# A change to a kernel

A Trainium2 kernel in raw Bass. Each change is traced through the code before it is run; then its result is given, and at the end why.

## The kernel

This version passes the check below. Parts that the changes do not touch are left out, as marked.

~~~python
from contextlib import ExitStack
import concourse.bass as bass
from concourse import mybir
P = 128
TOP = 2
RING = 3
LEAD = 1.6
ALU = mybir.AluOpType
ACT = mybir.ActivationFunctionType
F32 = mybir.dt.float32
F32R = mybir.dt.float32r
AX = mybir.AxisListType
LN_EPS = 1e-5
def key_units(chunks):
    return [list(range(c, min(c + 2, chunks))) for c in range(0, chunks, 2)]
COST = {"max": 1.0, "v": 1.2, "turn": 2.4, "g": 2.4, "shift": 1.2, "y": 1.0, "yt": 4.0, "xt": 1.5, "sums": 4.5,
        "router": 2.0, "wrow": 1.0, "v0": 0.0, "stats": 2.0, "normal": 1.0,
        "xn": 2.4, "rank": 5.0}
def plan(batches, pairs, chunks, heads_per_pair, tiles, blocks, halves):
    units = key_units(chunks)
    n_units = len(units)
    turns = [("turn", b, g) for b in range(batches) for g in range((chunks + 3) // 4)]
    per_batch = len(turns) // batches
    order = [(b, p) for b in range(batches) for p in range(pairs)]
    tasks = turns[:per_batch] + [("g", 0, 0)]
    n_v0 = 0
    late = []
    for n, (b, p) in enumerate(order):
        maxima = [("max", b, p, i, t, k) for i in range(heads_per_pair) for t in range(tiles)
                  for k in range(blocks)]
        put = dict(late)
        if n == 1:
            put.update({1: ("stats", 1), 3: ("stats", 2), 5: ("normal", 1), 6: ("stats", 3), 8: ("normal", 2),
                        10: ("xn", 0), 11: ("normal", 3), 14: ("xn", 1)})
        if n + 1 < len(order):
            nb, np_ = order[n + 1]
            if np_ == 0:
                for g in range(per_batch):
                    put[5 + 2 * g] = turns[nb * per_batch + g]
            put[len(maxima) - 3] = ("g", nb, np_)
        for m, task in enumerate(maxima):
            tasks.append(task)
            if n == 0 and n_v0 < chunks:
                tasks.append(("v0", n_v0))
                n_v0 += 1
            if m in put:
                tasks.append(put[m])
        late = [(2, ("shift", b, p))]
        if n == 0 or n + 1 == len(order):
            tasks.append(("shift", b, p))
            late = []
    last_of = {t: n + 1 for n, t in enumerate(tasks)}
    start = last_of[("shift", 0, 0)]
    main, held = [], []
    for b, p in order:
        q = order[order.index((b, p)) - 1] if (b, p) != (0, 0) else None
        for u, unit in enumerate(units):
            for j, c in enumerate(unit):
                if p == 0 and b:
                    main.append(("ring", ("v", b, c)))
                main.append(("scores", (b, p, u, j)))
            held += [("values", (b, p, u, j)) for j in range(len(unit))]
            if u % 2:
                main += held[:-4]
                held = held[-4:]
            elif u == n_units - 1:
                main += held[:4]
                held = held[4:]
            if q and u == 1:
                main.append(("take", q))
            if q and u == 2:
                main.append(("ring", ("sums",) + q))
            if q and q[1] == pairs - 1 and u in (4, 5):
                main.append(("ring", (("y", "yt")[u - 4], q[0])))
            if q and q[1] == 0 and q[0] and u == 0:
                main.append(("ring", ("xt", q[0] - 1)))
            if q and q[1] == 0 and q[0] and q[0] % (batches // halves) == 0:
                h = q[0] * halves // batches - 1
                if u in (3, 4, 6):
                    main.append({3: ("ring", ("router", h)), 4: ("rank", h), 6: ("ring", ("wrow", h))}[u])
    main += held + [("take", order[-1])]
    def cost(x):
        return COST[x[1][0]] if x[0] == "ring" else COST.get(x[0], 0.0)
    steps = sum(kind in ("scores", "values") for kind, _ in main)
    spread = steps * (batches * pairs - LEAD) / (batches * pairs)
    total = sum(COST[t[0]] for t in tasks[start:]) + sum(cost(x) for x in main)
    def event(task):
        return (task[0], task[1]) if task[0] in ("v0", "stats", "normal") else ("ring", task)
    out, done, step, spent, last = [event(t) for t in tasks[:start]], start, 0, 0.0, None
    for x in main:
        kind, w = x
        if kind in ("scores", "values"):
            step += 1
        if kind == "scores" or kind == "values" and last != "values":
            need = last_of[("shift", w[0], w[1])] if kind == "scores" else 0
            while done < len(tasks) and (done < need or spent + COST[tasks[done][0]] / 2 < total * step / spread):
                out.append(event(tasks[done]))
                spent += COST[tasks[done][0]]
                done += 1
        out.append(x)
        spent += cost(x)
        last = kind
    return out
def plan_experts(experts, chunks, halves, last_pair):
    b = last_pair[0]
    between = {0: [("ring", ("sums",) + last_pair)],
               1: [("ring", ("y", b))], 2: [("ring", ("yt", b))], 4: [("ring", ("xt", b))],
               5: [("ring", ("router", halves - 1))], 6: [("rank", halves - 1)],
               7: [("ring", ("wrow", halves - 1))]}
    out, n, done = [], 0, []
    for h in range(halves):
        for turn, e in enumerate([experts] + list(range(experts))):
            if e < experts:
                out.append(("ring", ("spread", h, e)))
            new = list(range(n, n + chunks))
            out += [("first", i) for i in new]
            out += [("weigh", i) for i in new if e < experts]
            out += [("second", i) for i in done]
            if h and turn == 0:
                out.append(("out", h - 1))
            if h and turn == 1:
                out.append(("back", h - 1))
            if h == 0:
                out += between.get(turn, [])
            done, n = new, n + chunks
    return out + [("second", i) for i in done] + [("out", halves - 1), ("back", halves - 1)]
def build(nc, x, ctx_768, Wq, Wk, Wv, Wo, bo, router_w, router_b, sw1, sb1, sw2, sb2, rw1, rb1, rw2, rb2, out):
    B, S, D = x.shape
    L, C = ctx_768.shape[1:]
    INNER = Wq.shape[1]
    E, _, H = rw1.shape
    DH = 64
    HEADS = INNER // DH
    PAIRS = HEADS // 2
    T = S // P
    NT = B * T
    FULL = L // P
    REST = L - FULL * P
    CH = FULL + 1
    UNITS = key_units(CH)
    NU = len(UNITS)
    ROWC = C
    BLOCKS = 4
    BW = -(-L // BLOCKS)
    BW += BW % 2
    SCALE = float(DH) ** -0.5
    NE = E + 1
    HK = H // P
    HALF = 512
    NHALF = B * S // HALF
    TH = HALF // P
    WLO = 32
    assert D == P and 2 * DH == P and 0 < REST <= P and C + 1 <= P
    steps = plan(B, PAIRS, CH, 2, T, BLOCKS, NHALF) + plan_experts(E, HK, NHALF, (B - 1, PAIRS - 1))
    ring_no = {w: k for k, w in enumerate(w for kind, w in steps if kind == "ring")}
    def turn_columns(g):
        return 4 * g * P, min(4 * g * P + 4 * P, L)
    def unit_no(b, p, u):
        return (b * PAIRS + p) * NU + u
    with ExitStack() as ctx:
        def sb(name, shape, dt=F32):
            return ctx.enter_context(nc.sbuf_tensor(name, shape, dt))
        def sem(name):
            return ctx.enter_context(nc.semaphore(name))
# ... lines 165 to 187 left out
        m_hi, m_lo = m_all[:, 0], m_all[:, 1]
        wo_sb = sb("wo_sb", [P, PAIRS, D])
        maxes = sb("maxes", [P, 2, 2 * T, BLOCKS])
        neg_max = sb("neg_max", [P, 2, 2 * T, C + 1])
        probs = sb("probs", [P, 4, 2, 2 * S])
        wv_sb = probs[0:C, 2, 0, :]
        wqT = probs[:, 3, 0, :].rearrange("p (c d) -> p c d", c=PAIRS)
# ... lines 195 to 197 left out
        ones = sb("ones", [P, DH])
# ... lines 199 to 213 left out
        b2_rows = sb("b2_rows", [P, D])
        select = sb("select", [P, E], F32R)
        selectf = sb("selectf", [P, E])
        before = sb("before", [P, E, E])
# ... lines 218 to 225 left out
        rank = sb("rank", [P, TH, E])
        weight = sb("weight", [P, TH, E])
        wrow = early[:].rearrange("p a b -> p (a b)").rearrange("p (t r) -> p t r", t=NT)
# ... lines 229 to 234 left out
        ps = ctx.enter_context(nc.psum_tensor("ps", [P, 8, 512], F32))
        def s_bank(n, c):
            return ps[:, 2 * (n % 2) + c, :]
        def ring(k):
            return ps[:, 4 + k % RING, :]
        o_bank = ps[:, 4 + RING, 0:S]
        HB = 3
        def out_bank(h):
            return ps[:, (7, 3)[h % 2], :]
        s_wqk, s_x0, s_x, s_wv = sem("loaded_wqk"), sem("loaded_x0"), sem("loaded_x"), sem("loaded_wv")
# ... lines 245 to 247 left out
        pool_done = sem("pool_done")
# ... lines 249 to 252 left out
        dve_done = sem("dve_done")
        setup_filled = sem("setup_filled")
        setup_taken = sem("setup_taken")
# ... lines 256 to 258 left out
        ring_taken = sem("ring_taken")
# ... lines 260 to 277 left out
        NI = len(items)
# ... lines 279 to 282 left out
        LAST_UNIT = B * PAIRS * NU
        assert (LAST_UNIT - 1) % 4 == 3
        @block.sync
        def _(sp):
            sp.dma_start(wq_sb[:], Wq).then_inc(s_wqk, 16)
            sp.dma_start(wk_sb[:], Wk).then_inc(s_wqk, 16)
            for b in range(B):
                if b >= 2:
                    sp.wait_ge(ring_taken, ring_no[("turn", b - 2, (CH + 3) // 4 - 1)] + 1)
                sp.dma_start(ctx_raw[:, b % 2, 0:FULL, :],
                             ctx_768[b, 0:FULL * P].rearrange("(p j) d -> p j d", j=FULL)).then_inc(s_ctx[b], 16)
                sp.dma_start(ctx_raw[0:REST, b % 2, FULL, :], ctx_768[b, FULL * P:L]).then_inc(s_ctx[b], 16)
                if b == 0:
                    sp.dma_start(wv_sb, Wv).then_inc(s_wv, 16)
                    sp.dma_start(w1_sb[:, 0:E], rw1.rearrange("e d h -> d e h")).then_inc(s_w1, 16)
                    sp.dma_start(w1_sb[:, E], sw1).then_inc(s_w1, 16)
                    sp.dma_start(rw_sb[:], router_w).then_inc(s_rw, 16)
                    sp.dma_start(rb_sb[:], router_b.rearrange("(o e) -> o e", o=1).to_broadcast([P, E])
                                 ).then_inc(s_rw, 16)
                    sp.dma_start(bias_rows[0:E * HK], rb1.rearrange("e (k p) -> (e k) p", p=P)).then_inc(s_bias, 16)
                    sp.dma_start(bias_rows[E * HK:NE * HK], sb1.rearrange("(k p) -> k p", p=P)).then_inc(s_bias, 16)
                    sp.dma_start(bias_rows[NE * HK:NE * HK + 1], bo.rearrange("(k p) -> k p", p=P)
                                 ).then_inc(s_bias, 16)
                if b == 1:
                    sp.dma_start(wo_sb[:], Wo.rearrange("(c p) d -> p c d", p=P)).then_inc(s_wo, 16)
                    sp.dma_start(w2_sb[:, 0:E], rw2.rearrange("e (k p) d -> p e k d", p=P)).then_inc(s_w2, 16)
                    sp.dma_start(w2_sb[:, E], sw2.rearrange("(k p) d -> p k d", p=P)).then_inc(s_w2, 16)
                    sp.wait_ge(pool_done, 3)
                    sp.dma_start(b2_rows[0:E], rb2).then_inc(s_b2, 16)
                    sp.dma_start(b2_rows[WLO:WLO + E], rb2).then_inc(s_b2, 16)
                    sp.dma_start(b2_rows[E:E + 1], sb2.rearrange("(o d) -> o d", o=1)).then_inc(s_b2, 16)
            for h in range(NHALF):
                sp.wait_ge(out_ready, h + 1)
                bb = HALF // S
                sp.dma_start(out[h * bb:(h + 1) * bb].rearrange("b (p j) d -> p b (j d)", j=T),
                             out_sb[:, h * TH:(h + 1) * TH, :].rearrange("p (b j) d -> p b (j d)", j=T)
                             ).then_inc(s_out, 16)
            sp.wait_ge(s_out, 16 * NHALF)
        @block.gpsimd
        def _(pool):
            g = nc.gpsimd
            done = [0]
            def own(ins):
                done[0] += 1
                ins.then_inc(pool_done, 1)
            def then_own(ins):
                own(ins)
                pool.wait_ge(pool_done, done[0])
            def inverse_roots(tiles, round_no):
                pool.wait_ge(var_ready, round_no)
                g.tensor_tensor(rstd[:, tiles], veps[:, tiles], neg_half[:, tiles], ALU.pow).then_inc(rstd_ready, 1)
            own(g.memset(neg_half[:], -0.5))
            then_own(g.memset(ident[:], 0.0))
            g.affine_select(out=ident[:], in_=ident[:], compare_op=ALU.not_equal, fill=1.0, base=0,
                            pattern=[[-1, P]], channel_multiplier=1).then_inc(consts_ready, 1)
            for ap, value in ((b2_rows, 0.0), (neg_max, 0.0), (ones, 1.0), (selectf, 0.0)):
                own(g.memset(ap[:], value))
            then_own(g.memset(before[:], 1.0))
            inverse_roots(slice(0, T), 1)
            pool.wait_ge(s_wv, 16)
            then_own(g.tensor_copy(wv_hi[:], wv_sb))
            g.tensor_tensor(wv_lo[:], wv_sb, wv_hi[:].bitcast(F32), ALU.subtract).then_inc(w_split, 1)
            for base in (0, -WLO):
                then_own(g.affine_select(out=selectf[:], in_=selectf[:], compare_op=ALU.not_equal, fill=1.0,
                                         base=base, pattern=[[-1, E]], channel_multiplier=1))
            g.tensor_copy(select[:], selectf[:]).then_inc(consts_ready, 1)
            g.affine_select(out=before[:], in_=before[:], compare_op=ALU.is_gt, fill=0.0, base=0,
                            pattern=[[1, E], [-1, E]], channel_multiplier=0).then_inc(consts_ready, 1)
# ... lines 351 to 354 left out
            pool.wait_ge(s_rw, 32)
            own(g.tensor_copy(w1_hi[:], w1_sb))
            then_own(g.tensor_copy(rw_hi[:], rw_sb[:]))
            g.tensor_tensor(w1_lo[:], w1_sb, w1_hi[:].bitcast(F32), ALU.subtract).then_inc(w_split, 1)
            g.tensor_tensor(rw_lo[:], rw_sb[:], rw_hi[:].bitcast(F32), ALU.subtract).then_inc(w_split, 1)
            pool.wait_ge(w_split, 3)
            for kind, w in steps:
                if kind == "stats":
                    inverse_roots(slice(w * T, w * T + T), w + 1)
                if kind == "ring" and w[0] == "yt":
                    inverse_roots(slice(w[1] * T, w[1] * T + T), B + w[1] + 1)
                if kind != "scores" or w[3]:
                    continue
                b, p, u, _ = w
                n, pair = unit_no(b, p, u), b * PAIRS + p
                acc = psum_keys[:, pair % 2]
                pool.wait_ge(probs_ready, n + 1)
# ... lines 372 to 374 left out
                if u == 1:
                    if pair >= 2:
                        pool.wait_ge(ring_filled, ring_no[("sums",) + divmod(pair - 2, PAIRS)] + 1)
                    g.tensor_tensor(acc, probs[:, (n - 1) % 4], pr, ALU.add).then_inc(summed, 1)
                elif u < NU - 1:
# ... lines 380 to 384 left out
        @block.scalar
        def _(act):
            xv = x_sb[:].rearrange("p (b j) d -> p b (j d)", j=T)
            xd = x.rearrange("b (p j) d -> p b (j d)", j=T)
            act.dma_start(xv[:, 0:1], xd[:, 0:1]).then_inc(s_x0, 16)
            act.dma_start(xv[:, 1:B], xd[:, 1:B]).then_inc(s_x, 16)
            act.wait_ge(setup_filled, 1)
            nc.scalar.copy(wqT, ps[:, 0, :].rearrange("p (c d) -> p c d", c=PAIRS)).then_inc(first_ready, 1)
            act.wait_ge(setup_filled, 2)
            nc.scalar.copy(wkT, ps[:, 1, 0:PAIRS * C].rearrange("p (c d) -> p c d", c=PAIRS)
                           ).then_inc(first_ready, 1)
            for kind, w in steps:
                if kind == "ring" and w[0] == "turn" and w[1] == 0:
                    act.wait_ge(ring_filled, ring_no[w] + 1)
                    c0, c1 = turn_columns(w[2])
                    nc.scalar.copy(ctxT_hi[0:C, 0, c0:c1], ring(ring_no[w])[0:C, 0:c1 - c0]).then_inc(turn_hi, 1)
                elif kind == "v0":
                    rows = P if w < FULL else REST
                    act.wait_ge(v0_filled, w + 1)
                    nc.scalar.copy(v_sb[0:rows, w, :], ps[0:rows, w % 4, :]).then_inc(v0_taken, 1)
                elif kind == "scores" and w[3] == 0:
                    n, u = unit_no(*w[:3]), w[2]
# ... lines 407 to 409 left out
                    if n >= 4:
                        act.wait_ge(values_done, n - 3)
                        pair, uu = (n - 4) // NU, (n - 4) % NU
                        act.wait_ge(summed, pair * (NU - 1) + max(uu, 1))
                    wide = len(UNITS[u])
                    rows = P if wide == 2 else REST
# ... lines 416 to 427 left out
                elif kind == "first":
                    n, e, k = w, items[w][1], items[w][2]
                    act.wait_ge(h_ready, n + 1)
                    if n == 0:
                        act.wait_ge(s_bias_turned, 1)
                        act.wait_ge(values_done, LAST_UNIT - 1)
                        act.wait_ge(summed, B * PAIRS * (NU - 1) - 2)
                    if n >= 4:
                        if items[n - 4][1] == E:
# ... lines 437 to 443 left out
        def _(dve):
            v = nc.vector
            count = [0]
            def then_own(ins):
                count[0] += 1
                ins.then_inc(dve_done, 1)
                dve.wait_ge(dve_done, count[0])
            def halves(hi, lo, src, signal):
                then_own(v.tensor_copy(hi, src))
                v.tensor_tensor(lo, src, hi.bitcast(F32), ALU.subtract).then_inc(signal, 1)
            def moments(src, tiles):
                for t in tiles:
                    ins = v.bn_stats(stats[:, t, :], src[:, t, :])
                then_own(ins)
                for t in tiles:
                    ins = v.bn_aggr(mv[:, t, :], stats[:, t, :])
                then_own(ins)
                ts = slice(tiles[0], tiles[-1] + 1)
                v.tensor_scalar(veps[:, ts], mv[:, ts, 1], LN_EPS, None, ALU.add).then_inc(var_ready, 1)
            def normal(src, tiles, round_no):
                dve.wait_ge(rstd_ready, round_no)
                for t in tiles:
                    ins = v.tensor_scalar(xn[:, t, :], src[:, t, :], mv[:, t, 0:1], rstd[:, t:t + 1],
                                          ALU.subtract, ALU.mult)
                ins.then_inc(xn_ready, 1)
            dve.wait_ge(s_x0, 16)
            moments(x_sb, range(T))
            normal(x_sb, range(T), 1)
            for i in range(2):
                dve.wait_ge(setup_filled, 3 + i)
                hs = slice(i, HEADS, 2)
                halves(m_hi[:, hs, :], m_lo[:, hs, :],
                       ps[:, 2 + i, 0:PAIRS * C].rearrange("p (h c) -> p h c", h=PAIRS), setup_taken)
            dve.wait_ge(setup_filled, 5)
            halves(xnT_hi[:, 0:S], xnT_lo[:, 0:S], ps[:, 7, 0:S], setup_taken)
            for kind, w in steps:
                if kind == "ring":
                    k = ring_no[w]
                    src = ring(k)
                    dve.wait_ge(ring_filled, k + 1)
                    b = w[1]
                    if w[0] == "xn":
                        t0 = T + 4 * b
                        t1 = min(t0 + 4, NT)
                        if b == 1:
                            v.tensor_copy(biasT[:], src[:, P * (t1 - t0):P * (t1 - t0) + NE * HK + 1]
                                          ).then_inc(s_bias_turned, 1)
                        halves(xnT_hi[:, t0 * P:t1 * P], xnT_lo[:, t0 * P:t1 * P], src[:, 0:(t1 - t0) * P], ring_taken)
                    elif w[0] == "turn":
                        c0, c1 = turn_columns(w[2])
                        if w[2] == 0 and b >= 2:
                            dve.wait_ge(scores_ready, unit_no(b - 2, PAIRS - 1, NU - 1) + 1)
                        if b == 0:
                            dve.wait_ge(turn_hi, w[2] + 1)
                            v.tensor_tensor(ctxT_lo[:, 0, c0:c1], src[0:C, 0:c1 - c0],
                                            ctxT_hi[0:C, 0, c0:c1].bitcast(F32), ALU.subtract
                                            ).then_inc(ring_taken, 1)
                            continue
                        halves(ctxT_hi[0:C, b % 2, c0:c1], ctxT_lo[:, b % 2, c0:c1], src[0:C, 0:c1 - c0], ring_taken)
                    elif w[0] == "g":
                        hs = slice(2 * w[2], 2 * w[2] + 2)
                        gv = src[0:C, :].rearrange("p (h s) -> p h s", h=2)
                        halves(g_hi[0:C, b % 2, hs, :], g_lo[:, b % 2, hs, :], gv, ring_taken)
                    elif w[0] == "v":
                        c = w[2]
                        rows = P if c < FULL else REST
                        if b >= 1:
                            dve.wait_ge(values_done, unit_no(b - 1, PAIRS - 1, c // 2) + 1)
                        v.tensor_copy(v_sb[0:rows, c, :], src[0:rows, :]).then_inc(ring_taken, 1)
                    elif w[0] == "max":
                        _, b, p, i, t, blk = w
                        v.tensor_reduce(maxes[:, p % 2, i * T + t, blk:blk + 1], src[:, 0:BW], AX.X,
                                        ALU.max).then_inc(ring_taken, 1)
                        if (i, t, blk) == (1, T - 1, BLOCKS - 1):
                            dve.wait_ge(ring_taken, k + 1)
                            v.tensor_reduce(neg_max[:, p % 2, :, C], maxes[:, p % 2, :, :], AX.X, ALU.max,
                                            negate=True).then_inc(max_ready, 1)
                    elif w[0] == "shift":
                        p = w[2]
                        v.tensor_copy(g_hi[C:C + 1, b % 2, 2 * p:2 * p + 2, :],
                                      src[C:C + 1, :].rearrange("p (h s) -> p h s", h=2)).then_inc(ring_taken, 1)
                    elif w[0] == "sums":
                        pair = b * PAIRS + w[2]
                        if pair:
                            dve.wait_ge(o_taken, pair)
                        v.reciprocal(rden[:], src[:, 0:S]).then_inc(ring_taken, 1)
                        dve.wait_ge(ring_taken, k + 1)
                        dve.wait_ge(o_raw_ready, pair + 1)
# ... lines 532 to 555 left out
                    elif w[0] == "wrow":
                        v.tensor_copy(wT[:, b * HALF:(b + 1) * HALF], src).then_inc(ring_taken, 1)
                elif kind == "rank":
                    dve.wait_ge(lexp_ready, w + 1)
# ... lines 560 to 586 left out
                elif kind == "weigh":
                    n, (h, e, k) = w, items[w]
                    dve.wait_ge(hid_ready, n + 1)
                    dve.wait_ge(ring_filled, ring_no[("spread", h, e)] + 1)
                    if weighed[n] == 1:
                        dve.wait_ge(values_done, LAST_UNIT)
                        dve.wait_ge(summed, B * PAIRS * (NU - 1))
                    if n >= 4:
                        dve.wait_ge(w2_done, n - 3)
                    ins = v.tensor_tensor(hid_w[:, n % 4, :], ring(ring_no[("spread", h, e)]), hid[:, n % 4, :],
                                          ALU.mult)
                    ins.then_inc(hidw_ready, 1)
# ... lines 599 to 605 left out
                    dve.wait_ge(back_filled, w + 1)
                    v.tensor_tensor(out_sb[:, w * TH:(w + 1) * TH, :],
                                    out_bank(w).rearrange("p (t d) -> p t d", t=TH),
                                    x1[:, w * TH:(w + 1) * TH, :], ALU.add).then_inc(out_ready, 1)
        @block.tensor
        def _(pe):
            mm, turn = nc.tensor.matmul, nc.tensor.transpose
            idr = ident[:]
            def three(dst, a_hi, a_lo, b_hi, b_lo, start=True, stop=True):
                mm(dst, a_hi, b_hi, start=start, stop=False)
                mm(dst, a_hi, b_lo, start=False, stop=False)
                return mm(dst, a_lo, b_hi, start=False, stop=stop)
            pe.wait_ge(consts_ready, 1)
            pe.wait_ge(s_wqk, 32)
            for c in range(PAIRS):
                ins = turn(ps[:, 0, c * D:(c + 1) * D], wq_sb[:, c * P:(c + 1) * P], idr)
            ins.then_inc(setup_filled, 1)
            for c in range(PAIRS):
                ins = turn(ps[:, 1, c * C:(c + 1) * C], wk_sb[:, c * P:(c + 1) * P], idr[0:C, 0:C])
            ins.then_inc(setup_filled, 1)
            pe.wait_ge(first_ready, 2)
            for h in range(HEADS):
                r = DH * (h % 2)
                ins = mm(ps[:, 2 + h % 2, (h // 2) * C:(h // 2 + 1) * C], wqT[r:r + DH, h // 2, :],
                         wkT[r:r + DH, h // 2, :], start=True, stop=True)
                if h >= HEADS - 2:
                    ins.then_inc(setup_filled, 1)
            pe.wait_ge(xn_ready, 1)
            for t in range(T):
                ins = turn(ps[:, 7, t * P:(t + 1) * P], xn[:, t, :], idr)
            ins.then_inc(setup_filled, 1)
            def ring_free(k):
                if k >= RING:
                    pe.wait_ge(ring_taken, k - RING + 1)
            for kind, w in steps:
                if kind == "ring":
                    k = ring_no[w]
                    dst = ring(k)
                    b = w[1]
                    ring_free(k)
                    if w[0] == "xn":
# ... lines 647 to 649 left out
                        for t in range(t0, t1):
                            ins = turn(dst[:, (t - t0) * P:(t - t0 + 1) * P], xn[:, t, :], idr)
                        if b == 1:
                            pe.wait_ge(s_bias, 48)
                            nb = NE * HK + 1
                            ins = turn(dst[:, (t1 - t0) * P:(t1 - t0) * P + nb], bias_rows[:, :], idr[0:nb, 0:nb])
                    elif w[0] == "turn":
                        if w[2] == 0:
                            pe.wait_ge(s_ctx[b], 32)
                        for c in range(4 * w[2], min(4 * w[2] + 4, CH)):
                            rows = P if c < FULL else REST
                            j = c - 4 * w[2]
                            ins = turn(dst[0:C, j * P:j * P + rows], ctx_raw[0:rows, b % 2, c, :],
                                       idr[0:rows, 0:rows])
                    elif w[0] == "g":
                        if b == 0 and w[2] == 0:
                            pe.wait_ge(setup_taken, 3)
                        if b and w[2] == 0:
                            pe.wait_ge(ring_taken, ring_no[("xn", 1)] + 1)
                        for i in range(2):
                            h = 2 * w[2] + i
                            q = slice(b * S, (b + 1) * S)
                            ins = three(dst[0:C, i * S:(i + 1) * S], m_hi[:, h, :], m_lo[:, h, :],
                                        xnT_hi[:, q], xnT_lo[:, q])
                    elif w[0] == "v":
                        c = w[2]
                        rows = P if c < FULL else REST
                        pe.wait_ge(w_split, 1)
                        pe.wait_ge(ring_taken, ring_no[("turn", b, c // 4)] + 1)
                        ks = slice(c * P, c * P + rows)
                        ins = three(dst[0:rows, :], ctxT_hi[0:C, b % 2, ks], ctxT_lo[:, b % 2, ks], wv_hi[:], wv_lo[:])
                    elif w[0] == "max":
                        _, b, p, i, t, blk = w
                        pe.wait_ge(ring_taken, ring_no[("g", b, p)] + 1)
                        k0 = min(blk * BW, L - BW)
                        ins = mm(dst[:, 0:BW], g_hi[0:C, b % 2, 2 * p + i, t * P:(t + 1) * P],
                                 ctxT_hi[0:C, b % 2, k0:k0 + BW], start=True, stop=True)
                    elif w[0] == "shift":
                        p = w[2]
                        pe.wait_ge(max_ready, b * PAIRS + p + 1)
                        for j in range(2 * T):
                            ins = turn(dst[0:C + 1, j * P:(j + 1) * P], neg_max[:, p % 2, j, :], idr)
                    elif w[0] == "sums":
                        pair = b * PAIRS + w[2]
                        pe.wait_ge(summed, (pair + 1) * (NU - 1))
                        for i in range(2):
                            ins = mm(dst[DH * i:DH * (i + 1), 0:S], ones[:, :],
                                     psum_keys[:, pair % 2, 0, i * S:(i + 1) * S], start=True, stop=True)
                    elif w[0] == "y":
                        pe.wait_ge(o_taken, (b + 1) * PAIRS)
                        pe.wait_ge(s_wo, 16)
                        for c in range(PAIRS):
                            ins = mm(dst[:, 0:S], wo_sb[:, c, :], oT[:, b % 2, c, :], start=(c == 0),
                                     stop=(c == PAIRS - 1))
                    elif w[0] == "yt":
                        pe.wait_ge(ring_taken, ring_no[("y", b)] + 1)
                        for t in range(T):
                            ins = turn(dst[:, t * D:(t + 1) * D], yT[:, t * P:(t + 1) * P], idr)
                    elif w[0] == "xt":
                        pe.wait_ge(xn_ready, B + b + 1)
                        for t in range(T):
                            ins = turn(dst[:, t * P:(t + 1) * P], xn[:, b * T + t, :], idr)
                    elif w[0] == "router":
                        pe.wait_ge(w_split, 3)
                        pe.wait_ge(ring_taken, ring_no[("xt", (b + 1) * B // NHALF - 1)] + 1)
                        for t in range(TH):
                            q = slice((b * TH + t) * P, (b * TH + t + 1) * P)
# ... lines 717 to 721 left out
                    elif w[0] == "spread":
                        h, e = w[1:]
                        pe.wait_ge(ring_taken, ring_no[("wrow", h)] + 1)
                        ins = mm(dst, select[:, e:e + 1].to_broadcast([P, P]), wT[:, h * HALF:(h + 1) * HALF],
                                 start=True, stop=True)
                    ins.then_inc(ring_filled, 1)
                elif kind == "scores":
# ... lines 729 to 733 left out
                    if j == 0:
                        pe.wait_ge(ring_taken, ring_no[("shift", b, p)] + 1)
                        if n >= 2:
                            pe.wait_ge(probs_ready, n - 1)
# ... lines 738 to 741 left out
                    gl = g_lo[:, b % 2, 2 * p:2 * p + 2, :].rearrange("p h s -> p (h s)")
                    mm(dst, ctxT_hi[:, b % 2, ks], gh, start=True, stop=False)
                    mm(dst, ctxT_hi[0:C, b % 2, ks], gl, start=False, stop=False)
                    ins = mm(dst, ctxT_lo[:, b % 2, ks], gh[0:C], start=False, stop=True)
                    if c == UNITS[u][-1]:
                        ins.then_inc(scores_ready, 1)
                elif kind == "values":
                    b, p, u, j = w
                    n, pair, c = unit_no(b, p, u), b * PAIRS + p, UNITS[u][j]
                    if j == 0:
                        pe.wait_ge(probs_ready, n + 1)
                        if u == 0 and pair:
                            pe.wait_ge(o_raw_ready, pair)
                    rows = P if c < FULL else REST
                    if p == 0 and b:
                        pe.wait_ge(ring_taken, ring_no[("v", b, c)] + 1)
                    for i in range(2):
                        h = 2 * p + i
                        ins = mm(o_bank[DH * i:DH * (i + 1), :], v_sb[0:rows, c, h * DH:(h + 1) * DH],
                                 probs[0:rows, n % 4, j, i * S:(i + 1) * S], start=(c == 0), stop=(c == CH - 1))
                    if c == UNITS[u][-1]:
                        ins.then_inc(values_done, 1)
                elif kind == "v0":
                    c = w
                    rows = P if c < FULL else REST
                    pe.wait_ge(w_split, 1)
                    pe.wait_ge(ring_taken, ring_no[("turn", 0, c // 4)] + 1)
                    if c == 0:
                        pe.wait_ge(setup_taken, 2)
                    if c >= 4:
                        pe.wait_ge(v0_taken, c - 3)
                    ks = slice(c * P, c * P + rows)
                    three(ps[0:rows, c % 4, :], ctxT_hi[0:C, 0, ks], ctxT_lo[:, 0, ks], wv_hi[:], wv_lo[:]
                          ).then_inc(v0_filled, 1)
                elif kind == "first":
                    n, (h, e, k) = w, items[w]
                    if n == 0:
                        pe.wait_ge(probs_ready, LAST_UNIT)
                        pe.wait_ge(w_split, 3)
                    if n >= HB:
                        pe.wait_ge(hid_ready, n - HB + 1)
                    pe.wait_ge(ring_taken, ring_no[("xt", (h + 1) * B // NHALF - 1)] + 1)
                    q = slice(h * HALF, (h + 1) * HALF)
                    ks = slice(k * P, (k + 1) * P)
                    three(ps[:, n % HB, :], w1_hi[:, e, ks], w1_lo[:, e, ks], xnT_hi[:, q], xnT_lo[:, q]
                          ).then_inc(h_ready, 1)
                elif kind == "second":
# ... lines 789 to 791 left out
                    if n % per == 0:
                        pe.wait_ge(o_raw_ready, B * PAIRS)
                        pe.wait_ge(s_b2, 48)
                        pe.wait_ge(s_w2, 32)
                        pe.wait_ge(ring_taken, ring_no[("wrow", h)] + 1)
                        mm(acc, b2_rows[:], wT[:, h * HALF:(h + 1) * HALF].bitcast(F32), start=True, stop=False)
                    if e == E:
                        pe.wait_ge(hid_ready, n + 1)
                        src = hid
                    else:
                        pe.wait_ge(hidw_ready, weighed[n])
# ... lines 803 to 810 left out
_INS = ["x", "ctx_768", "L0_xattn_Wq", "L0_xattn_Wk", "L0_xattn_Wv", "L0_xattn_Wo", "L0_xattn_bo",
        "L0_ffn_router_w", "L0_ffn_router_b", "L0_ffn_sw1", "L0_ffn_sb1", "L0_ffn_sw2", "L0_ffn_sb2",
        "L0_ffn_rw1", "L0_ffn_rb1", "L0_ffn_rw2", "L0_ffn_rb2"]
def kernel(**inputs):
# ... lines 815 to 820 left out
    for name in _INS:
        a = _np.ascontiguousarray(inputs[name])
        arrays[f"in_{name}_dram"] = a
        args.append(nc.dram_tensor(f"in_{name}_dram", a.shape, _mybir.dt.from_np(a.dtype), kind="ExternalInput").ap())
    shape = inputs["x"].shape
    out = nc.dram_tensor("out_0_dram", shape, _mybir.dt.from_np(_np.dtype("float32")), kind="ExternalOutput").ap()
# ... lines 827 to 830 left out
~~~

## The check

Each version is built for the chip and then run in the instruction-level simulator with its race detector on. The run must end, and the outputs must be finite and agree with the reference within bounds. A version can fail by a data race, a semaphore race, a deadlock, NaN or inf, wrong values, a read of memory that it has not written, or a refusal by the build. The simulator fills memory that was never written with NaN and refuses most reads of bytes that still belong to an earlier tile. The race detector takes semaphore waits and drains, with what follows from them, as order. Queue order serves between TensorE's matmuls and transposes, except in the row-tile case below; on another engine it does not order a compute instruction's write after an earlier compute instruction's read, whatever the distance. It also counts as data races, when nothing orders them, two engines on one PSUM bank and 32-partition quadrant, reads included; two matmuls from different row tiles of one tiling mode into one bank and quadrant; and two Pool instructions in which different Q7 cores both read or both write the same 16 partitions, the cores being counted from each operand's start partition. A wait on an engine's compute instruction covers its earlier compute instructions. Most reads of SBUF or PSUM bytes last written under another tensor's name are refused, padding included.

## Change 1, to the kernel above

~~~diff
--- before.py
+++ after.py
@@ -2,8 +2,10 @@
 import concourse.bass as bass
 from concourse import mybir
 P = 128
+WARM = 16
 TOP = 2
 RING = 3
+MOST = 2
 LEAD = 1.6
 ALU = mybir.AluOpType
 ACT = mybir.ActivationFunctionType
@@ -13,7 +15,7 @@
 LN_EPS = 1e-5
 def key_units(chunks):
     return [list(range(c, min(c + 2, chunks))) for c in range(0, chunks, 2)]
-COST = {"max": 1.0, "v": 1.2, "turn": 2.4, "g": 2.4, "shift": 1.2, "y": 1.0, "yt": 4.0, "xt": 1.5, "sums": 4.5,
+COST = {"max": 1.3, "v": 1.2, "turn": 2.4, "g": 2.4, "shift": 1.2, "y": 1.0, "yt": 6.0, "xt": 1.5, "sums": 4.5,
         "router": 2.0, "wrow": 1.0, "v0": 0.0, "stats": 2.0, "normal": 1.0,
         "xn": 2.4, "rank": 5.0}
 def plan(batches, pairs, chunks, heads_per_pair, tiles, blocks, halves):
@@ -22,7 +24,7 @@
     turns = [("turn", b, g) for b in range(batches) for g in range((chunks + 3) // 4)]
     per_batch = len(turns) // batches
     order = [(b, p) for b in range(batches) for p in range(pairs)]
-    tasks = turns[:per_batch] + [("g", 0, 0)]
+    tasks = [("g", 0, 0)] + turns[:per_batch]
     n_v0 = 0
     late = []
     for n, (b, p) in enumerate(order):
@@ -40,17 +42,20 @@
             put[len(maxima) - 3] = ("g", nb, np_)
         for m, task in enumerate(maxima):
             tasks.append(task)
-            if n == 0 and n_v0 < chunks:
+            if n == 0 and m % 2 and n_v0 < chunks:
                 tasks.append(("v0", n_v0))
                 n_v0 += 1
             if m in put:
                 tasks.append(put[m])
         late = [(2, ("shift", b, p))]
-        if n == 0 or n + 1 == len(order):
+        if n == 0:
+            rest = [("v0", c) for c in range(n_v0, chunks)]
+            tasks += rest[:2] + [("shift", b, p)] + rest[2:]
+            start = len(tasks)
+            late = []
+        if n + 1 == len(order):
             tasks.append(("shift", b, p))
-            late = []
     last_of = {t: n + 1 for n, t in enumerate(tasks)}
-    start = last_of[("shift", 0, 0)]
     main, held = [], []
     for b, p in order:
         q = order[order.index((b, p)) - 1] if (b, p) != (0, 0) else None
@@ -81,7 +86,7 @@
     main += held + [("take", order[-1])]
     def cost(x):
         return COST[x[1][0]] if x[0] == "ring" else COST.get(x[0], 0.0)
-    steps = sum(kind in ("scores", "values") for kind, _ in main)
+    steps = sum(kind == "scores" for kind, _ in main)
     spread = steps * (batches * pairs - LEAD) / (batches * pairs)
     total = sum(COST[t[0]] for t in tasks[start:]) + sum(cost(x) for x in main)
     def event(task):
@@ -89,24 +94,26 @@
     out, done, step, spent, last = [event(t) for t in tasks[:start]], start, 0, 0.0, None
     for x in main:
         kind, w = x
-        if kind in ("scores", "values"):
+        if kind == "scores":
             step += 1
         if kind == "scores" or kind == "values" and last != "values":
             need = last_of[("shift", w[0], w[1])] if kind == "scores" else 0
-            while done < len(tasks) and (done < need or spent + COST[tasks[done][0]] / 2 < total * step / spread):
+            put = 0
+            while done < len(tasks) and (done < need or put < MOST and spent + COST[tasks[done][0]] / 2 < total * step / spread):
                 out.append(event(tasks[done]))
                 spent += COST[tasks[done][0]]
                 done += 1
+                put += 1
         out.append(x)
         spent += cost(x)
         last = kind
     return out
 def plan_experts(experts, chunks, halves, last_pair):
     b = last_pair[0]
-    between = {0: [("ring", ("sums",) + last_pair)],
-               1: [("ring", ("y", b))], 2: [("ring", ("yt", b))], 4: [("ring", ("xt", b))],
-               5: [("ring", ("router", halves - 1))], 6: [("rank", halves - 1)],
-               7: [("ring", ("wrow", halves - 1))]}
+    between = {1: [("ring", ("sums",) + last_pair)],
+               2: [("ring", ("y", b))], 3: [("ring", ("yt", b))], 5: [("ring", ("xt", b))],
+               6: [("ring", ("router", halves - 1))], 7: [("rank", halves - 1)],
+               8: [("ring", ("wrow", halves - 1))]}
     out, n, done = [], 0, []
     for h in range(halves):
         for turn, e in enumerate([experts] + list(range(experts))):
@@ -307,7 +314,7 @@
                     sp.dma_start(wo_sb[:], Wo.rearrange("(c p) d -> p c d", p=P)).then_inc(s_wo, 16)
                     sp.dma_start(w2_sb[:, 0:E], rw2.rearrange("e (k p) d -> p e k d", p=P)).then_inc(s_w2, 16)
                     sp.dma_start(w2_sb[:, E], sw2.rearrange("(k p) d -> p k d", p=P)).then_inc(s_w2, 16)
-                    sp.wait_ge(pool_done, 3)
+                    sp.wait_ge(pool_done, 4)
                     sp.dma_start(b2_rows[0:E], rb2).then_inc(s_b2, 16)
                     sp.dma_start(b2_rows[WLO:WLO + E], rb2).then_inc(s_b2, 16)
                     sp.dma_start(b2_rows[E:E + 1], sb2.rearrange("(o d) -> o d", o=1)).then_inc(s_b2, 16)
@@ -331,11 +338,12 @@
             def inverse_roots(tiles, round_no):
                 pool.wait_ge(var_ready, round_no)
                 g.tensor_tensor(rstd[:, tiles], veps[:, tiles], neg_half[:, tiles], ALU.pow).then_inc(rstd_ready, 1)
+            own(g.memset(ones[:], 1.0))
             own(g.memset(neg_half[:], -0.5))
             then_own(g.memset(ident[:], 0.0))
             g.affine_select(out=ident[:], in_=ident[:], compare_op=ALU.not_equal, fill=1.0, base=0,
                             pattern=[[-1, P]], channel_multiplier=1).then_inc(consts_ready, 1)
-            for ap, value in ((b2_rows, 0.0), (neg_max, 0.0), (ones, 1.0), (selectf, 0.0)):
+            for ap, value in ((b2_rows, 0.0), (neg_max, 0.0), (selectf, 0.0)):
                 own(g.memset(ap[:], value))
             then_own(g.memset(before[:], 1.0))
             inverse_roots(slice(0, T), 1)
@@ -469,13 +477,17 @@
             dve.wait_ge(s_x0, 16)
             moments(x_sb, range(T))
             normal(x_sb, range(T), 1)
-            for i in range(2):
+            def m_halves(i):
+                hp = PAIRS // 2
                 dve.wait_ge(setup_filled, 3 + i)
-                hs = slice(i, HEADS, 2)
-                halves(m_hi[:, hs, :], m_lo[:, hs, :],
-                       ps[:, 2 + i, 0:PAIRS * C].rearrange("p (h c) -> p h c", h=PAIRS), setup_taken)
+                hi, lo = (m.rearrange("p (a two) c -> p two a c", two=2)[:, :, i * hp:(i + 1) * hp, :]
+                          for m in (m_hi, m_lo))
+                src = ps[:, (2, 0)[i]:(4, 2)[i], 0:hp * C].rearrange("p two (a c) -> p two a c", a=hp)
+                halves(hi, lo, src, setup_taken)
+            m_halves(0)
             dve.wait_ge(setup_filled, 5)
             halves(xnT_hi[:, 0:S], xnT_lo[:, 0:S], ps[:, 7, 0:S], setup_taken)
+            m_halves(1)
             for kind, w in steps:
                 if kind == "ring":
                     k = ring_no[w]
@@ -615,6 +627,9 @@
                 mm(dst, a_hi, b_hi, start=start, stop=False)
                 mm(dst, a_hi, b_lo, start=False, stop=False)
                 return mm(dst, a_lo, b_hi, start=False, stop=stop)
+            pe.wait_ge(pool_done, 1)
+            for _ in range(WARM):
+                mm(ps[0:DH, 4, 0:DH], ones[:], ones[:], start=True, stop=True)
             pe.wait_ge(consts_ready, 1)
             pe.wait_ge(s_wqk, 32)
             for c in range(PAIRS):
@@ -626,9 +641,10 @@
             pe.wait_ge(first_ready, 2)
             for h in range(HEADS):
                 r = DH * (h % 2)
-                ins = mm(ps[:, 2 + h % 2, (h // 2) * C:(h // 2 + 1) * C], wqT[r:r + DH, h // 2, :],
+                i, j = divmod(h, HEADS // 2)
+                ins = mm(ps[:, (2, 0)[i] + h % 2, (j // 2) * C:(j // 2 + 1) * C], wqT[r:r + DH, h // 2, :],
                          wkT[r:r + DH, h // 2, :], start=True, stop=True)
-                if h >= HEADS - 2:
+                if h % (HEADS // 2) == HEADS // 2 - 1:
                     ins.then_inc(setup_filled, 1)
             pe.wait_ge(xn_ready, 1)
             for t in range(T):
@@ -662,8 +678,8 @@
                             ins = turn(dst[0:C, j * P:j * P + rows], ctx_raw[0:rows, b % 2, c, :],
                                        idr[0:rows, 0:rows])
                     elif w[0] == "g":
-                        if b == 0 and w[2] == 0:
-                            pe.wait_ge(setup_taken, 3)
+                        if b == 0:
+                            pe.wait_ge(setup_taken, 2 if w[2] < PAIRS // 2 else 3)
                         if b and w[2] == 0:
                             pe.wait_ge(ring_taken, ring_no[("xn", 1)] + 1)
                         for i in range(2):
@@ -680,8 +696,9 @@
                         ins = three(dst[0:rows, :], ctxT_hi[0:C, b % 2, ks], ctxT_lo[:, b % 2, ks], wv_hi[:], wv_lo[:])
                     elif w[0] == "max":
                         _, b, p, i, t, blk = w
-                        pe.wait_ge(ring_taken, ring_no[("g", b, p)] + 1)
                         k0 = min(blk * BW, L - BW)
+                        pe.wait_ge(ring_taken, max(ring_no[("g", b, p)],
+                                                   ring_no[("turn", b, (k0 + BW - 1) // (4 * P))]) + 1)
                         ins = mm(dst[:, 0:BW], g_hi[0:C, b % 2, 2 * p + i, t * P:(t + 1) * P],
                                  ctxT_hi[0:C, b % 2, k0:k0 + BW], start=True, stop=True)
                     elif w[0] == "shift":
@@ -767,7 +784,7 @@
                     pe.wait_ge(w_split, 1)
                     pe.wait_ge(ring_taken, ring_no[("turn", 0, c // 4)] + 1)
                     if c == 0:
-                        pe.wait_ge(setup_taken, 2)
+                        pe.wait_ge(setup_taken, 3)
                     if c >= 4:
                         pe.wait_ge(v0_taken, c - 3)
                     ks = slice(c * P, c * P + rows)
~~~

### Trace

1. The diff, in order.
- `WARM`, `MOST` and `COST`: schedule constants.
- `plan`: `("g",0,0)` moves ahead of the first turns. `v0` goes after every second maximum, with the rest placed around the first shift. `start` becomes `len(tasks)`. Pacing counts scores only, with at most two unforced tasks per slot.
- `plan_experts`: the `between` keys 0,1,2,4,5,6,7 become 1,2,3,5,6,7,8.
- Sync: the `pool_done` wait goes from 3 to 4.
- Pool: the `ones` memset moves to the front.
- DVE: `m_halves` reads two banks at once, and the xn split goes between its two calls.
- PE: 16 warm matmuls into bank 4; head products into banks 2,3 then 0,1; `setup_filled` increments move; the `g`, `max` and `v0` waits change.

2. Sizes. `ring(k)` fills a 512-wide bank, `g` holds 2*S columns and `v0` fills 512. The numbers used here are S=256, T=2, HEADS=8, PAIRS=4. The code uses u up to 6, and the old plan had to fit all v0 into 16 maxima, so CH is 13 to 16 with four turns. B=4 is taken for the pacing estimate.

3. `pool_done`. New order: ones 1, neg_half 2, ident 3, b2_rows 4. Sync fills `b2_rows` after `sp.wait_ge(pool_done, 4)`, which covers the memset. PE waits for 1, which is exactly `ones`. The later sums matmuls read the same `ones`, so they are covered too. `then_own` still waits its own running count.

4. Warm matmuls. `mm(ps[0:DH,4,0:DH], ones[:], ones[:])` has K=128, M=64, N=64: fp32 from SBUF into one bank, legal. Does another engine touch bank 4 at that time? Its first reader is DVE on ring entry 0, after `ring_filled` 1. The next writer is PE's `g` with K=128 and start=True, so queue order serves.

5. Head products. i,j = divmod(h,4): h=0 bank 2 column 0; h=1 bank 3 column 0; h=2 bank 2 column C; h=3 bank 3 column C, increment to 3. h=4..7 repeat in banks 0,1, increment to 4. Each bank holds one parity, hence one row tile (0 or 64). Do banks 0,1 still hold data that ACT reads? `pe.wait_ge(first_ready, 2)` precedes all heads and covers both ACT copies, and those had waited for the transposes. Reuse by another row tile is ordered by the same chain.

6. `m_halves`. With hp=2, call 0 waits `setup_filled` 3, reads banks 2:4 as two x a x c, and writes heads 2a+two for a=0,1, i.e. heads 0..3. Call 1 takes a=2,3, heads 4..7, from banks 0:2. h=6 sits in bank 0 at column C; its destination is a=3, two=0. The mapping agrees. While DVE reads 2,3, PE writes 0,1, then 7, which are other banks. Call 1 comes after `setup_filled` 5. Each subtraction has one PSUM input. The pattern has three free dimensions; the Trainium skill's vector page on scalar operands describes the tensor-tensor layout as three 3-D patterns, and its SBUF page counts an operand's dimensions as step/count pairs beside the partition count. Three therefore fit.

7. `setup_taken`: heads 0..3 give 1, xn gives 2, heads 4..7 give 3. `g(0,0)` and `g(0,1)` use heads 0..3 and wait 2, which also covers `xnT` for batch 0. `g(0,2)` and `g(0,3)` wait 3. `v0` overwrites banks 0..3 and waits 3. Bank 7's split is inside 2. This closes.

8. Ring prelude. k=0 is g and k=1..4 are turns. Turn k=3 waits `ring_taken` 1 and k=4 waits 2. ACT copies each turn, then DVE waits `turn_hi` and increments `ring_taken`. Could a max read unturned columns? With BW at most 512, block 0 waits for turn 0, block 1's last column for turn 1, and the last block, ending at L-1, for turn 3. DVE's in-order increments cover the smaller turns. In later batches the turns precede g, and max() picks g.

9. `v0` around the shift. With CH=16, eight are emitted within the maxima, two before the shift and six after, all before `start` and so before any scores. ACT follows in the same order, and PE waits `v0_taken` c-3. ACT's `probs_ready` follows its v0 copies, so the values matmuls see `v_sb`. The guard between ACT's last v0 reads and the first scores in the same banks lies in left-out lines. The old plan needed it as well, since neither the shift nor DVE covers ACT; the lines are not seen.

10. Pacing. Can `("ring",("v",b,0))` appear before `turn(b,0)`, which would hang PE? The forced placement happens only at scores, after v. With about 409 of task cost and 155 of main cost, the target is about 39 per pair. At batch 1's start it is 157, less about 14 of sums, leaving 143 for tasks; tasks through turns(1) need about 97. At batch 2: roughly 256 against 204. At batch 3: roughly 361 against 311. About 20 slots per pair at two tasks each exceed the 22 or fewer tasks, so `MOST` does not starve it.

11. Can tasks run too early? `turn(2,0)` falls near pair 5.8, and its DVE wait is for batch 0's scores, ended at pair 4. `turn(3,0)` falls near 9.9 against 8. No cycle appears. The last shift is still forced, so every task is emitted. The `late` variable left set on the last pair is unused.

12. Experts: sums of the last pair now follows the first weighs. Could `hid_w` overwrite `psum_keys` before PE's sums reads it? The allocation of `hid_w` is left out. The printed guards fit `probs`: ACT's first waits `LAST_UNIT - 1` and summed minus 2, which frees slots 0,1; DVE's weigh waits `LAST_UNIT` and the full summed count, which frees slots 2,3. The assert `(LAST_UNIT - 1) % 4 == 3` matches that. These waits stand explicitly, not through the sums event, so they survive the move.

13. Experts, cycles. Turn 1: spread(0,0), firsts, weighs, seconds of turn 0, sums. Those seconds wait `hid_ready` and `o_raw_ready`, both supplied by ACT without sums. DVE reaches sums after the weighs; PE reaches it without needing turn 1's seconds. y, yt, xt, router, rank and wrow keep their order. First of half 1 needs xt (turn 5), and spread(1,0) needs wrow (turn 8). Both precede.

14. Key 8 exists only if E is at least 8, since turns run 0..E. The old key 7 needed only E>=7. With E=7 the build would miss `("wrow", 1)`. E is not printed; a usual count of 8 makes turn 8 the last of half 0. A residual risk.

15. Weighing. No certain fault was found. The riskiest new access is the head products into banks 0,1 and their later reuse by v0, closed by `pe.wait_ge(first_ready, 2)` and `pe.wait_ge(setup_taken, 3)`. The left-out guards and E remain the doubts. The forecast is a pass.

Verdict before the run: it passes the check (chance of passing: 83 in 100).

### Result

The version passed the check.

## Why change 1 passed

A near version failed with a data race:

~~~text
PsumBankConflict: PSUM bank conflict (core 0): DVE READ(ps) and the earlier PE WRITE(ps) both use PSUM bank 2, partitions 0-31, and nothing orders them: the earlier instruction is PE instruction #31 and engine DVE is only synchronized with PE instructions through #28.
Prior Instruction I-2490 :  PE Matmult out=[dt.float32@ps_set+1312:[[4096, 128], [1, 96]]] in=[dt.float32@probs_set+3872:[[4096, 64], [1, 96]], dt.float32@probs_set+3456:[[4096, 64], [1, 128]]] start_tensor_calc=True stop_tensor_calc=True tile_size=(64, 128) tile_position=(0, 0) 
[cut]
~~~

From that version to this one:

~~~diff
--- before.py
+++ after.py
@@ -483,5 +483,5 @@
                 hi, lo = (m.rearrange("p (a two) c -> p two a c", two=2)[:, :, i * hp:(i + 1) * hp, :]
                           for m in (m_hi, m_lo))
-                src = ps[:, 2:4, i * hp * C:(i + 1) * hp * C].rearrange("p two (a c) -> p two a c", a=hp)
+                src = ps[:, (2, 0)[i]:(4, 2)[i], 0:hp * C].rearrange("p two (a c) -> p two a c", a=hp)
                 halves(hi, lo, src, setup_taken)
             m_halves(0)
@@ -642,5 +642,6 @@
             for h in range(HEADS):
                 r = DH * (h % 2)
-                ins = mm(ps[:, 2 + h % 2, (h // 2) * C:(h // 2 + 1) * C], wqT[r:r + DH, h // 2, :],
+                i, j = divmod(h, HEADS // 2)
+                ins = mm(ps[:, (2, 0)[i] + h % 2, (j // 2) * C:(j // 2 + 1) * C], wqT[r:r + DH, h // 2, :],
                          wkT[r:r + DH, h // 2, :], start=True, stop=True)
                 if h % (HEADS // 2) == HEADS // 2 - 1:
~~~

The fragile place is `m_halves(0)`. It starts after `dve.wait_ge(setup_filled, 3 + i)` with i = 0, while PE may still be issuing heads 4 to 7. The line that keeps it right is `mm(ps[:, (2, 0)[i] + h % 2, (j // 2) * C:(j // 2 + 1) * C]`. Heads 0 to 3 land in banks 2 and 3, heads 4 to 7 in banks 0 and 1. DVE reads `(2, 0)[i]:(4, 2)[i]`, so the first read and the later writes share no bank. Banks 0 and 1 are free because `pe.wait_ge(first_ready, 2)` covers both ACT copies.

The near version kept all heads in `2 + h % 2`. Its message gives output offset 1312, which is 1024 + 288: bank 2, column 3*96. That is head 6. Counting 16 warm matmuls and 8 transposes, head 3 is #28 and head 6 is #31, exactly the two numbers in the message. DVE read columns 0 to 191 and PE wrote 288 to 383: disjoint bytes, same bank and quadrant. The check's text makes that a data race, and the Trainium skill's PSUM page reports a hardware collision at disjoint columns too.

The trace in hindsight. The forecast was right. Steps 5 and 6 decided it, through "which are other banks".

Step 10 has false counts, under its own B=4 and CH=16. "22 or fewer tasks": the second pair has 16 maxima, 8 layer-norm tasks and one g, 25. "about 409" is 406.2 and "about 155" is 158.6; their sum hardly moves, so about 39 per pair holds. "about 97" is 87.8, "204" is 195.0 and "311" is 302.2. The true needs are smaller and 25 stays below 40, so its conclusion stands.

The result settles step 14's door: `between` key 8 must be reached, so E is at least 8. It also settles, for this check, step 9's guard before the first scores and step 12's placement of `hid_w`; both rested on left-out lines. B and CH in steps 2 and 10 were assumed.

To carry over. When a wait is moved earlier so that one engine reads part of a PSUM result while TensorE writes the rest, check that the two parts lie in different banks (or quadrants), since disjoint columns of one bank still collide.
